# A change to a kernel

A Trainium2 kernel in raw Bass. Each change is traced through the code before it is run; then its result is given, and at the end why.

## The inputs

The reference program's inputs, by name, type and shape:

~~~text
L0_attn_a_x: float32 [16, 256, 128]
L0_attn_a_Wq: float32 [128, 128]
L0_attn_a_bq: float32 [128]
L0_attn_a_Wk: float32 [128, 128]
L0_attn_a_bk: float32 [128]
L0_attn_a_Wv: float32 [128, 128]
L0_attn_a_bv: float32 [128]
L0_attn_a_W1: float32 [128, 128]
L0_attn_a_b1: float32 [128]
L0_attn_a_W2: float32 [512, 128]
L0_attn_a_b2: float32 [512]
L0_attn_a_W3: float32 [128, 512]
L0_attn_a_b3: float32 [128]
L0_attn_b_Wq: float32 [128, 128]
L0_attn_b_bq: float32 [128]
L0_attn_b_Wk: float32 [2, 128, 128]
L0_attn_b_bk: float32 [2, 128]
L0_attn_b_Wv: float32 [2, 128, 128]
L0_attn_b_bv: float32 [2, 128]
L0_attn_b_Wo: float32 [128, 128]
L0_attn_b_bo: float32 [128]
L0_attn_b_ln_g: float32 [128]
L0_attn_b_ln_b: float32 [128]
L0_ffn_router_w: float32 [8, 128]
L0_ffn_w1: float32 [8, 512, 128]
L0_ffn_w2: float32 [8, 128, 512]
L1_attn_a_in_proj_w: float32 [512, 128]
L1_attn_a_conv_w: float32 [256, 1, 4]
L1_attn_a_x_proj_w: float32 [96, 256]
L1_attn_a_dt_proj_w: float32 [256, 64]
L1_attn_a_dt_proj_b: float32 [256]
L1_attn_a_A_log: float32 [256, 16]
L1_attn_a_D: float32 [256]
L1_attn_a_out_proj_w: float32 [128, 256]
L1_attn_b_W_qkv: float32 [128, 384]
L1_attn_b_W_proj: float32 [128, 128]
L1_attn_b_b_proj: float32 [128]
L1_attn_b_lambda_q1: float32 [4]
L1_attn_b_lambda_k1: float32 [4]
L1_attn_b_lambda_q2: float32 [4]
L1_attn_b_lambda_k2: float32 [4]
L1_attn_b_subln_w: float32 [8]
L1_ffn_Wg: float32 [128, 8]
L1_ffn_W1: float32 [8, 128, 256]
L1_ffn_W2: float32 [8, 256, 128]
L2_attn_a_W_in: float32 [512, 128]
L2_attn_a_W_x: float32 [34, 256]
L2_attn_a_W_dt: float32 [256, 1]
L2_attn_a_b_dt: float32 [256]
L2_attn_a_A_log: float32 [256, 16]
L2_attn_a_B_bias: float32 [16]
L2_attn_a_C_bias: float32 [16]
L2_attn_a_B_norm_w: float32 [16]
L2_attn_a_C_norm_w: float32 [16]
L2_attn_a_rope_freqs: float32 [8]
L2_attn_a_D: float32 [256]
L2_attn_a_W_out: float32 [128, 256]
L2_attn_b_W_Q: float32 [128, 1024]
L2_attn_b_W_K: float32 [128, 1024]
L2_attn_b_W_V: float32 [128, 1024]
L2_attn_b_gn_weight: float32 [128]
L2_attn_b_gn_bias: float32 [128]
L2_ffn_signatures_raw: float32 [64, 128]
L2_ffn_knot_values: float32 [8]
L2_ffn_temperature: float32 [1]
L2_ffn_compress_w1: float32 [128, 32]
L2_ffn_compress_b1: float32 [32]
L2_ffn_compress_w2: float32 [32, 2]
L2_ffn_compress_b2: float32 [2]
L2_ffn_spline_w1: float32 [64, 2, 16]
L2_ffn_spline_b1: float32 [64, 16]
L2_ffn_spline_w2: float32 [64, 16, 1]
L2_ffn_spline_b2: float32 [64, 1]
L2_ffn_directions: float32 [64, 128]
L2_ffn_norm_gamma: float32 [128]
L2_ffn_norm_beta: float32 [128]
L2_ffn_output_scale: float32 [1]
L3_attn_a_q_w: float32 [128, 128]
L3_attn_a_kv_w: float32 [16, 128]
L3_attn_a_proj_w: float32 [128, 128]
L3_attn_a_proj_b: float32 [128]
L3_attn_b_Wq: float32 [128, 128]
L3_attn_b_bq: float32 [128]
L3_attn_b_Wk: float32 [128, 128]
L3_attn_b_bk: float32 [128]
L3_attn_b_Wv: float32 [128, 128]
L3_attn_b_bv: float32 [128]
L3_attn_b_Wo: float32 [128, 128]
L3_attn_b_bo: float32 [128]
L3_attn_b_g1: float32 [128]
L3_attn_b_be1: float32 [128]
L3_attn_b_W1: float32 [128, 512]
L3_attn_b_b1: float32 [512]
L3_attn_b_W2: float32 [512, 128]
L3_attn_b_b2: float32 [128]
L3_attn_b_g2: float32 [128]
L3_attn_b_be2: float32 [128]
L3_ffn_router_w: float32 [8, 128]
L3_ffn_router_b: float32 [8]
L3_ffn_w1: float32 [8, 1024, 128]
L3_ffn_b1: float32 [8, 1024]
L3_ffn_w2: float32 [8, 128, 512]
L3_ffn_b2: float32 [8, 128]
~~~

## The kernel

This version passes the check below. Parts that the changes do not touch are left out, as marked.

~~~python
from contextlib import ExitStack
import numpy as np
import concourse.bass as bass
from concourse import mybir
F32 = mybir.dt.float32
BF16 = mybir.dt.bfloat16
U32 = mybir.dt.uint32
I32 = mybir.dt.int32
ALU = mybir.AluOpType
ACT = mybir.ActivationFunctionType
AX = mybir.AxisListType
P = 128
BATCH, SEQ, D = 16, 256, 128
TOKENS = BATCH * SEQ
TILES = TOKENS // P
GT = 4
GROUP = GT * P
# ... lines 18 to 21 left out
class Scope:
# ... lines 23 to 30 left out
    def sb(self, name, shape, dt=F32):
        return self.stack.enter_context(self.nc.sbuf_tensor(f"{self.name}_{name}", shape, dt))
# ... lines 33 to 36 left out
    def two_ps(self, name, shape):
        return [self.ps(f"{name}{m}", shape) for m in range(2)]
    def sem(self, name):
        self.sems.append(self.stack.enter_context(self.nc.semaphore(f"{self.name}_{name}")))
        return self.sems[-1]
    def clear(self):
        for sem in self.sems:
# ... lines 44 to 56 left out
def flat(ap):
    return ap.rearrange("p a n -> p (a n)")
def tile(buf, t):
    return flat(buf[:, bass.ds(t, 1), :])
def load_first(nc, k):
    NT, NC = 64, 8
    NS = NC + NT
    PART = TILES // 4
    with Scope(nc, "load") as s:
        ident_loaded, sig_loaded = s.sem("ident_loaded"), s.sem("sig_loaded")
        x_loaded = [s.sem(f"x_loaded{i}") for i in range(4)]
        raw, q, low = s.sb("raw", [P, NT]), s.sb("q", [P, NT]), s.sb("low", [P, NT])
        block = s.block()
        @block.sync
        def _(sp):
            sp.dma_start(raw[:], k.dram["L2f_sig"]).then_inc(sig_loaded, 16)
            for i in range(4):
                some = slice(i * PART, (i + 1) * PART)
# ... lines 75 to 114 left out
        for first in range(0, 24, fill_tiles):
# ... lines 116 to 141 left out
def layer_norm(nc, k, name, project=None, n_out=0, loads=(), store_rows=False):
    with Scope(nc, name) as s:
# ... lines 144 to 151 left out
        turned = [s.ps(f"turned{i}", [P, GROUP]) for i in range(3)]
# ... lines 153 to 159 left out
        def _(sp):
            for buf, src, loaded in loads:
                sp.dma_start(buf, src).then_inc(loaded, 16)
            if store_rows:
                rows = k.rows_x[0:TOKENS, :].rearrange("(p t) d -> p t d", t=TILES)
                for h in range(2):
                    sp.wait_ge(rows_ready, (h + 1) * GROUPS // 2)
                    half = slice(h * TILES // 2, (h + 1) * TILES // 2)
                    sp.dma_start(rows[:, half, :], k.XN[:, half, :]).then_inc(k.rows_stored, 16)
        @block.vector
        def _(dve):
# ... lines 171 to 173 left out
            def find_moments(c):
                some = slice(*chunks[c])
# ... lines 176 to 185 left out
                nc.vector.tensor_tensor(rstd[:, some], rstd[:, some], half_gap[:, some], ALU.add).then_inc(moments, 1)
            def invert(c):
                some = slice(*chunks[c])
# ... lines 189 to 247 left out
        def _(act):
            def root(c):
                act.wait_ge(moments, c + 1)
                nc.scalar.activation(rstd[:, slice(*chunks[c])], rstd[:, slice(*chunks[c])], ACT.Sqrt).then_inc(ready, 1)
# ... lines 252 to 257 left out
            for g in range(GROUPS):
                act.wait_ge(turned_ready, g + 1)
                nc.scalar.copy(k.XNT[:, g * GROUP:(g + 1) * GROUP], turned[g % 3][:]).then_inc(cols_ready, 1)
# ... lines 261 to 339 left out
def sparse_experts(nc, k, name, consts, choices, up_chunks, chunks, gated=False):
    HT = TILES // 2
    per_group = 10 if choices == 2 else 12
    NH = -(-(choices * HT + 7) // per_group) * per_group
    NT, NG = 2 * NH, 2 * NH // per_group
    UP = up_chunks * P
    before, carry, carry8, steps, tile_no = (consts[f"c_{n}"] for n in ("before", "carry16", "carry8", "steps", "tile_no"))
    with Scope(nc, name) as s:
        mask, incl, pos = s.sb("mask", [P, 2, 8, HT]), s.sb("incl", [P, 2, 8, HT]), s.sb("pos", [P, 2, 8, HT])
        reach, tiles, ends, base = s.sb("reach", [P, 16, HT]), s.sb("tiles", [P, 16]), s.sb("ends", [P, 16]), s.sb("base", [P, 16])
        high, low, total = s.sb("high", [P, TILES]), s.sb("low", [P, TILES]), s.sb("total", [P, TILES])
        slots = s.sb("slots", [P, 2, TILES], U32)
        own = s.sb("own", [P, 2, NH, 7])
        expert, expert_no = s.sb("expert", [P, NT]), s.sb("expert_no", [P, NT], U32)
        hit, gates = s.sb("hit", [P, 2, HT, 8]), s.sb("gates", [P, 2, TILES])
        grouped = lambda buf: buf.rearrange("p (j d) -> p j d", d=D)
        xin = [grouped(k.XNT[:, i * 12 * D:(i * 12 + per_group) * D]) for i in range(2)]
        yout = [grouped(flat(buf[:])[:, 0:per_group * D]) for buf in (k.LOG, k.PICK)]
        back = s.sb("back", [P, 8, D])
        xt = [s.sb(f"xt{i}", [P, P]) for i in range(3)]
        own_w1 = [s.sb(f"own_w1{i}", [P, UP]) for i in range(3)]
        W = chunks * P
        hid = [s.sb(f"hid{i}", [P, chunks, P]) for i in range(3)]
        if gated:
            biases = k.bufs["L3_ffn_b1"]
            gates_t, spread = s.sb("gates_t", [P, 2, P]), s.sb("spread", [P, HT, D])
# ... lines 366 to 368 left out
        turned, down = s.two_ps("turned", [P, P]), s.two_ps("down", [P, D])
# ... lines 370 to 374 left out
        masked, ranked, slots_ready, experts_ready = (s.sem(n) for n in ("masked", "ranked", "slots_ready", "experts_ready"))
# ... lines 376 to 378 left out
        landed = [[s.sem(f"landed{i}{part}") for part in range(2)] for i in range(2)]
        kept = [s.sem(f"kept{i}") for i in range(2)]
        turned_up, xt_ready, w1_ready, up_ready, shifted, silu_ready, hid_ready, down_ready, y_ready, added = (s.sem(n) for n in (
            "turned_up", "xt_ready", "w1_ready", "up_ready", "shifted", "silu_ready", "hid_ready", "down_ready", "y_ready", "added"))
        s.sems.append(consts["landed"])
# ... lines 384 to 390 left out
        def take_w1(engine, copy, j):
            first = engine.value_load(expert_no[0:1, j:j + 1], min_val=0, max_val=7) * UP
            since(engine, up_ready, j - 2)
            copy(own_w1[j % 3][:], w1[:, bass.ds(first, UP)]).then_inc(w1_ready, 1)
# ... lines 395 to 399 left out
        def _(dve):
            nc.vector.tensor_copy(mask[:], k.KEEP[:].rearrange("p (h t) e -> p h e t", h=2)).then_inc(masked, 1)
            dve.wait_ge(consts["landed"], consts["loads"])
            dve.wait_ge(ranked, 1)
            before_ps, tile_ps = ranks
# ... lines 405 to 442 left out
            nc.vector.tensor_copy(expert_no[:], expert[:]).then_inc(experts_ready, 1)
# ... lines 444 to 455 left out
            def take_xt(j):
                dve.wait_ge(turned_up, j + 1)
                since(dve, up_ready, j - 2)
                nc.vector.tensor_copy(xt[j % 3][:], turned[j % 2][:]).then_inc(xt_ready, 1)
            def shift(j):
                first = nc.vector.value_load(expert_no[0:1, j:j + 1], min_val=0, max_val=7) * up_chunks
# ... lines 462 to 503 left out
        def _(act):
            def keep_y(j):
# ... lines 506 to 509 left out
                nc.scalar.copy(yout[g % 2][:, i, :], down[j % 2][:]).then_inc(y_ready, 1)
# ... lines 511 to 515 left out
            act.wait_ge(experts_ready, 1)
# ... lines 517 to 534 left out
        def _(pool):
# ... lines 536 to 548 left out
            for n in range(2 * choices * HT):
# ... lines 550 to 555 left out
                nc.gpsimd.indirect_dma_start(back[:, n % 8, :], None, k.slots_y[h][0:NH * P, :], bass.IndirectOffsetOnAxis(slots[:, c, t:t + 1], 0)).then_inc(returned[n % 8], 16)
        @block.sync
        def _(sp):
# ... lines 559 to 561 left out
            def load(g):
# ... lines 563 to 565 left out
                half = per_group // 2
                for part in range(2):
                    some = slice(part * half, (part + 1) * half)
                    sp.dma_start(xin[g % 2][:, some, :], rows(k.slots_x, g)[:, some, :]).then_inc(landed[g % 2][part], 16)
# ... lines 570 to 577 left out
        def _(pe):
            pe.wait_ge(consts["landed"], consts["loads"])
            pe.wait_ge(masked, 1)
            nc.tensor.matmul(ranks[0], before[:], mask[:].rearrange("p h e t -> p (h e t)"), start=True, stop=True)
            nc.tensor.matmul(ranks[1], k.ones[:], mask[:].rearrange("p h e t -> p (h e t)"), start=True, stop=True).then_inc(ranked, 1)
            if gated:
# ... lines 584 to 589 left out
                for g in range(GROUPS):
# ... lines 591 to 593 left out
                    nc.tensor.matmul(bias_ps[g % 4], gates_t[:, h, :], spread[:, q:q + GT, :], start=True, stop=True).then_inc(bias_up, 1)
                pe.wait_ge(bias_added, GROUPS)
            pe.wait_ge(experts_ready, 1)
            def turn(j):
                g, i = divmod(j, per_group)
                part, rest = divmod(i, per_group // 2)
                if rest == 0:
                    pe.wait_ge(landed[g % 2][part], 16 * (g // 2 + 1))
                since(pe, xt_ready, j - 1)
                nc.tensor.transpose(turned[j % 2][:], xin[g % 2][:, i, :], k.ident[:]).then_inc(turned_up, 1)
            def go_up(j):
                pe.wait_ge(xt_ready, j + 1)
# ... lines 606 to 614 left out
            def go_down(j):
                first = nc.tensor.value_load(expert_no[0:1, j:j + 1], min_val=0, max_val=7) * W
# ... lines 617 to 630 left out
                    go_down(j - 1)
def sorted_experts(nc, k, name, consts, up_chunks, chunks, gated=False):
    NT = 2 * TILES + 7
    PAIRS, SPAN = 2 * TILES, 8
    RING, LAG = 8, 6 if gated else 5
# ... lines 636 to 655 stand in the diff
        xt = [s.sb(f"xt{i}", [P, P]) for i in range(3)]
        own_w1 = [s.sb(f"own_w1{i}", [P, UP]) for i in range(3)]
        hid = [s.sb(f"hid{i}", [P, chunks, P]) for i in range(3)]
        if gated:
            biases = k.bufs["L3_ffn_b1"]
            EARLY = 3
            gates_t, spread = s.sb("gates_t", [P, 2, P]), s.sb("spread", [P, TILES // 2, D])
# ... lines 663 to 677 stand in the diff
        returned = [s.sem(f"returned{i}") for i in range(TILES // PIECE)]
        turned_up, xt_ready, w1_ready, up_ready, shifted, silu_ready, hid_ready, down_ready, y_ready = (s.sem(n) for n in (
            "turned_up", "xt_ready", "w1_ready", "up_ready", "shifted", "silu_ready", "hid_ready", "down_ready", "y_ready"))
        s.sems.append(consts["landed"])
        block = s.block()
        w1, w2 = k.up, k.down
# ... lines 684 to 688 left out
        def per_pair(ap, g, n):
            return ap[:, g * SPAN:(g + 1) * SPAN].rearrange("p (n a) -> p n a", a=1).to_broadcast([P, SPAN, n])
        def per_span(ap, n):
            return ap.rearrange("p (a n) -> p a n", a=1).to_broadcast([P, SPAN, n])
        @block.vector
        def _(dve):
            line = lambda buf: buf[:].rearrange("p e t -> p (e t)")
            by_token = pos[:].rearrange("p e t -> p t e")
            nc.vector.tensor_copy(mask[:], k.KEEP[:].rearrange("p t e -> p e t")).then_inc(masked, 1)
            dve.wait_ge(consts["landed"], consts["loads"])
            dve.wait_ge(ranked, 1)
# ... lines 700 to 712 left out
            nc.vector.scalar_tensor_tensor(out=pos[:], in0=base[:].rearrange("p (e a) -> p e a", a=1).to_broadcast([P, 8, TILES]),
                                           scalar=float(P), in1=pos[:], op0=ALU.mult, op1=ALU.add)
            dve.drain()
            nc.vector.tensor_tensor(pos[:], pos[:], mask[:], ALU.mult)
            dve.drain()
            nc.vector.tensor_reduce(slot[:, 1, :], by_token, AX.X, ALU.max)
            nc.vector.tensor_reduce(total[:], by_token, AX.X, ALU.add)
# ... lines 720 to 723 left out
            dve.drain()
            nc.vector.tensor_scalar(start[:], rounded[:], -STEP_OF_128, None, ALU.add)
            nc.vector.scalar_tensor_tensor(out=place[:], in0=rounded[:], scalar=-STEP_OF_128, in1=slot[:].rearrange("p c t -> p (c t)"),
                                           op0=ALU.add, op1=ALU.subtract)
            dve.drain()
# ... lines 729 to 736 stand in the diff
            nc.vector.tensor_reduce(expert[:], own[:], AX.X, ALU.add)
# ... lines 738 to 746 stand in the diff
            nc.vector.tensor_scalar(from_row[:], from_row[:], 1, None, ALU.logical_shift_right).then_inc(rows_known, 1)
            nc.vector.tensor_copy(to_row[:], row[:]).then_inc(rows_known, 1)
            for c in range(2):
                nc.vector.tensor_tensor(hit[:], by_token, per_tile(slot[:, c, :]), ALU.is_equal)
# ... lines 751 to 762 stand in the diff
                since(dve, silu_ready, j - 2)
                for n, (to, came) in enumerate(((shifted_b, up_b), (shifted_a, up))):
                    bias = biases[:, bass.ds(first + (1 - n) * chunks, chunks)].rearrange("p (c a) -> p c a", a=1).to_broadcast([P, chunks, P])
                    nc.vector.tensor_tensor(to[j % 3][:], came[j % 2][:], bias, ALU.add).then_inc(shifted, 1)
            def gate_hid(j):
                dve.wait_ge(silu_ready, j + 1)
                since(dve, down_ready, j - 2)
                nc.vector.tensor_tensor(hid[j % 3][:], silu[j % 3][:], shifted_b[j % 3][:], ALU.mult).then_inc(hid_ready, 1)
            def add_bias(g):
                dve.wait_ge(bias_kept, g + 1)
# ... lines 773 to 785 stand in the diff
                        dve.drain()
                if k.out is None:
                    for t in range(i * PIECE, (i + 1) * PIECE):
                        nc.vector.bn_stats(k.stats[:, t, :], k.X[:, t, :])
            take_xt(0)
# ... lines 791 to 800 left out
            if gated:
                gate_hid(NT - 1)
            dve.drain()
            for i in range(TILES // PIECE):
                combine(i)
# ... lines 806 to 815 stand in the diff
            def take_w1(j):
                first = nc.scalar.value_load(expert_no[0:1, j:j + 1], min_val=0, max_val=7) * UP
                since(act, up_ready, j - 2)
                nc.scalar.copy(own_w1[j % 3][:], w1[:, bass.ds(first, UP)]).then_inc(w1_ready, 1)
            def keep_y(j):
                act.wait_ge(down_ready, j + 1)
# ... lines 822 to 833 stand in the diff
                    keep_bias(g)
            for g in range(PAIRS // SPAN):
                scale(g)
            act.wait_ge(experts_ready, 1)
            take_w1(0)
# ... lines 839 to 842 left out
            for j in range(NT):
# ... lines 844 to 849 left out
                else:
                    act.wait_ge(up_ready, j + 1)
                    since(act, down_ready, j - 2)
                    nc.scalar.activation(hid[j % 3][:], up[j % 2][:], ACT.Gelu).then_inc(hid_ready, 1)
                if j > 1:
# ... lines 855 to 860 stand in the diff
                since(pool, turned_up, j - RING + 1)
                nc.gpsimd.indirect_dma_start(xin[j % RING], None, k.rows_x[:, :],
                                             bass.IndirectOffsetOnAxis(from_row[:, j:j + 1], 0)).then_inc(gathered[j % RING], 16)
            def scatter(j):
                pool.wait_ge(y_ready, j + 1)
# ... lines 866 to 873 left out
            pool.wait_ge(rows_known, 1)
            for j in range(NT):
                gather(j)
                if j == LAG:
                    pool.wait_ge(rows_known, 2)
# ... lines 879 to 883 left out
        def _(sp):
            for i in range(RING):
                sp.wait_ge(scattered[i], 16 * (moved[i] + len(range(i, NT, RING))))
            for i in range(TILES // PIECE):
                h, first = divmod(i * PIECE, TILES // 2)
                src = k.rows_y[0:2 * TOKENS, :].rearrange("(p t c) d -> p t c d", t=TILES, c=2)
                sp.dma_start(both[h][:, first:first + PIECE, :, :], src[:, i * PIECE:(i + 1) * PIECE, :, :]).then_inc(returned[i], 16)
            if k.out is not None:
                for i in range(TILES // PIECE):
                    sp.wait_ge(finished, i + 1)
                    sp.dma_start(k.out[:, i * PIECE:(i + 1) * PIECE, :], k.X[:, i * PIECE:(i + 1) * PIECE, :]).then_inc(k.stored, 16)
                sp.wait_ge(k.stored, 16 * (TILES // PIECE))
        @block.tensor
        def _(pe):
            def add_up(g):
                if g >= 4:
                    pe.wait_ge(bias_kept, g - 3)
                h, q = divmod(g * GT, TILES // 2)
# ... lines 902 to 923 stand in the diff
                    add_up(g)
                pe.wait_ge(bias_kept, GROUPS)
            pe.wait_ge(experts_ready, 1)
# ... lines 927 to 933 stand in the diff
                if gated:
                    since(pe, shifted, 2 * (j - 1))
                else:
                    since(pe, hid_ready, j - 1)
                for c in range(up_chunks):
                    out = (up, up_b)[c // chunks][j % 2]
                    last = nc.tensor.matmul(out[:, c % chunks, :], own_w1[j % 3][:, c * P:(c + 1) * P], xt[j % 3][:], start=True, stop=True)
                last.then_inc(up_ready, 1)
            def go_down(j):
                first = nc.tensor.value_load(expert_no[0:1, j:j + 1], min_val=0, max_val=7) * W
                pe.wait_ge(hid_ready, j + 1)
                since(pe, y_ready, j - 1)
                for c in range(chunks):
                    last = nc.tensor.matmul(down[j % 2][:, 0:D], hid[j % 3][:, c, :], w2[:, bass.ds(first + c * D, D)], start=(c == 0), stop=(c == chunks - 1))
# ... lines 948 to 953 left out
                    turn(j + 2)
                if j + 1 < NT:
                    go_up(j + 1)
                if j > 0:
                    go_down(j - 1)
# ... lines 959 to 965 stand in the diff
def sparse_consts(nc, k, s):
    landed = s.sem("consts_landed")
    shapes = [("c_before", [P, P]), ("c_carry16", [P, 256]), ("c_carry8", [P, 16]), ("c_steps", [P, 16]), ("c_tile_no", [P, 40])]
    bufs = {n: s.sb(n, shape) for n, shape in shapes}
    bufs["landed"], bufs["loads"] = landed, 16 * len(shapes)
    return bufs, [(bufs[n][:], k.dram[n], landed) for n, _ in shapes]
def l0_ffn(nc, k, name):
    with Scope(nc, name) as s:
        consts, loads = sorted_consts(nc, k, s)
        layer_norm(nc, k, name + "_ln", k.bufs["L0_ffn_router"], 8, loads=loads, store_rows=True)
        softmax8(nc, k, name + "_gate", False)
        sorted_experts(nc, k, name + "_ffn", consts, 4, 4)
def l3_ffn(nc, k, name):
    with Scope(nc, name) as s:
        consts, loads = sorted_consts(nc, k, s)
# ... lines 981 to 983 left out
def claim_by_capacity(nc, k, name):
    cap = TOKENS // 8
    BITS = 30
    with Scope(nc, name) as s:
        before, carry, weight = s.sb("before", [P, P]), s.sb("carry", [P, 8 * TILES]), s.sb("weight", [P, 8, TILES])
        p = s.sb("p", [P, 8, TILES])
        floor, cand, bits = s.sb("floor", [P, 8], U32), s.sb("cand", [P, 4], U32), s.sb("bits", [P, BITS // 2, 4], U32)
        best, taken, counts, reach = s.sb("best", [P, 1]), s.sb("taken", [P, 4]), s.sb("counts", [P, 4]), s.sb("reach", [P, 3, 256])
        turned, same, lines = s.sb("turned", [P, 256]), s.sb("same", [P, P]), s.sb("lines", [8, P])
        cmp, tie = s.sb("cmp", [P, 8, TILES]), s.sb("tie", [P, 8, TILES])
        rank, claim, q = s.sb("rank", [P, 8, TILES]), s.sb("claim", [P, 8, TILES]), s.sb("q", [P, 8, TILES])
        some, count, room = s.sb("some", [P, TILES]), s.sb("count", [P, 8]), s.sb("room", [P, 8])
        totals, total = s.ps("totals", [P, 4]), s.ps("total", [P, 8])
        turned_ps, floors_ps = s.ps("turned_ps", [P, 256]), s.ps("floors_ps", [P, 8])
        ties_before, ties_tile = s.ps("ties_before", [P, 8 * TILES]), s.ps("ties_tile", [P, 8 * TILES])
        loaded, counted, totalled = s.sem("loaded"), s.sem("counted"), s.sem("totalled")
        tied, ranked = s.sem("tied"), s.sem("ranked")
        turned_up, lined, floored = (s.sem(n) for n in ("turned_up", "lined", "floored"))
# ... lines 1002 to 1009 left out
        def _(sp):
            sp.dma_start(same[:], k.dram["c_same_expert"]).then_inc(loaded, 16)
            sp.dma_start(before[:], k.dram["c_before"]).then_inc(loaded, 16)
            sp.dma_start(carry[:], k.dram["c_not_first_tile"]).then_inc(loaded, 16)
            sp.dma_start(weight[:].rearrange("p e t -> p (e t)"), k.dram["c_early_first"]).then_inc(loaded, 16)
        @block.vector
        def _(dve):
# ... lines 1017 to 1021 left out
            dve.wait_ge(turned_up, 1)
# ... lines 1023 to 1035 left out
            nc.vector.tensor_copy(lines[:], best[0:8, 0:1].to_broadcast([8, P])).then_inc(lined, 1)
# ... lines 1037 to 1043 left out
            nc.vector.tensor_reduce(count[:], claim[:], AX.X, ALU.add).then_inc(tied, 1)
            dve.wait_ge(loaded, 64)
            dve.wait_ge(ranked, 1)
# ... lines 1047 to 1083 left out
        def _(pe):
            for h in range(2):
                last = nc.tensor.transpose(turned_ps[:, h * P:(h + 1) * P], k.GATE[:, h * 16:(h + 1) * 16, :].rearrange("p t e -> p (t e)"), k.ident[:])
            last.then_inc(turned_up, 1)
# ... lines 1088 to 1091 left out
            pe.wait_ge(lined, 1)
            nc.tensor.transpose(floors_ps[:], lines[:], k.ident[0:8, 0:8]).then_inc(floored, 1)
# ... lines 1094 to 1097 left out
            nc.tensor.matmul(ties_tile[:], k.ones[:], ties, start=True, stop=True).then_inc(ranked, 1)
def l1_ffn(nc, k, name):
    with Scope(nc, name) as s:
        consts, loads = sparse_consts(nc, k, s)
# ... lines 1102 to 1114 left out
def l0_attn_a(nc, k, name):
    PAIRS = BATCH // 2
    with Scope(nc, name) as s:
# ... lines 1118 to 1134 left out
        rooted, unit, turned, qk_ready = s.sem("rooted"), s.sem("unit"), s.sem("turned"), s.sem("qk_ready")
# ... lines 1136 to 1151 left out
        def _(pe):
# ... lines 1153 to 1158 left out
            def turn(u, m):
# ... lines 1160 to 1163 left out
                last.then_inc(turned, 1)
# ... lines 1165 to 1225 left out
        def _(act):
            def keep_x(u, m):
                nc.scalar.copy(xg[m][:], k.XNT[:, bass.ds(u * SEQ, SEQ)]).then_inc(xg_ready, 1)
# ... lines 1229 to 1231 left out
            def keep_qk(u, m):
                act.wait_ge(turned, u + 1)
# ... lines 1234 to 1268 left out
        def _(dve):
            def add_bias(u, m):
# ... lines 1271 to 1276 left out
                nc.vector.tensor_reduce(norm[m][:], sq[m][:].rearrange("p t (i d) -> p (t i) d", d=D), AX.X, ALU.add).then_inc(squared, 1)
            def scale(u, m):
# ... lines 1279 to 1314 left out
def l0_attn_b(nc, k, name):
    QK = 3 * D
    HD = 8
    PAIRS = BATCH // 2
    with Scope(nc, name) as s:
# ... lines 1320 to 1352 left out
        def _(pool):
            nc.gpsimd.memset(minus[:], -0.5)
            pool.drain()
            with pool.Fori(0, PAIRS) as pair:
                for m in range(2):
                    pool.wait_ge(var_ready, pair * 2 + (m + 1))
                    nc.gpsimd.tensor_tensor(rstd[m][:], rstd[m][:], minus[:], ALU.pow).then_inc(rstd_ready, 1)
        @block.tensor
        def _(pe):
            def project(u, m):
                pe.wait_ge(xg_ready, u + 1)
                since(pe, biased, u)
                for t in range(TPB):
                    xt = xg[m][:, t * P:(t + 1) * P]
# ... lines 1367 to 1417 left out
        def _(act):
            def keep_x(u, m):
                nc.scalar.copy(xg[m][:], k.XNT[:, bass.ds(u * SEQ, SEQ)]).then_inc(xg_ready, 1)
# ... lines 1421 to 1450 left out
        def _(dve):
# ... lines 1452 to 1465 left out
            def scale(u, m):
# ... lines 1467 to 1519 left out
def l3_attn_b(nc, k, name):
    HD, CH = 8, 4
    PAIRS = BATCH // 2
    with Scope(nc, name) as s:
# ... lines 1524 to 1535 left out
        rows, at, hid = s.two("rows", [P, TPB, D]), s.two("at", [P, SEQ]), s.two("hid", [P, CH, SEQ])
# ... lines 1537 to 1771 left out
def l3_attn_a(nc, k, name):
    H, HD, WIN = 16, 8, 32
# ... lines 1774 to 1791 left out
        exped, turned, pt_ready, o_up, o_ready = s.sem("exped"), s.sem("turned"), s.sem("pt_ready"), s.sem("o_up"), s.sem("o_ready")
# ... lines 1793 to 1967 left out
ED, CHH, NST = 256, 2, 16
# ... lines 1969 to 1976 left out
        spare = [k.XN[:, i * CHH * GT:(i + 1) * CHH * GT, :].rearrange("p (i t) d -> p i (t d)", i=CHH) for i in range(4)]
# ... lines 1978 to 2007 left out
    def pe_state(self, pe, g, par, n, first, last_group, between, begun=False):
# ... lines 2009 to 2038 left out
        copy = nc.gpsimd.tensor_copy(rows, source)
# ... lines 2040 to 2091 left out
        raw, soft, y = s.sb("raw", [P, CHH, GROUP]), s.sb("soft", [P, CHH, GROUP]), s.sb("y", [P, CHH, GROUP])
# ... lines 2093 to 2333 left out
def l2_attn_a(nc, k, name):
# ... lines 2335 to 2339 left out
    BC, DT, LAM = 2 * NST, 32, 64
# ... lines 2341 to 2363 left out
        raw = s.sb("raw", [P, CHH, GROUP])
# ... lines 2365 to 2373 left out
        mean_up, root_ready, v_ready, turned, vt_ready = (s.sem(n) for n in ("mean_up", "root_ready", "v_ready", "turned", "vt_ready"))
# ... lines 2375 to 2740 left out
def l2_attn_b(nc, k, name):
    H, ROT = 8, 64
    HALF = ROT // 2
    PAIRS = H // 2
# ... lines 2745 to 2976 left out
def l2_ffn(nc, k, name):
    NT, NC, KN = 64, 8, 8
    NS = NC + NT
# ... lines 2980 to 2984 left out
        at = s.sb("at", [P, TILES * NS])
        over = [s.sb(f"over{i}", [P, TILES * NS]) for i in range(2)]
        gates = s.sb("gates", [P, TILES, NS])
        top, own, off = s.sb("top", [P, TILES]), s.sb("own", [P, TILES, NC]), s.sb("off", [P, TILES, NC])
# ... lines 2989 to 3056 left out
    with Scope(nc, name + "_mix") as s:
# ... lines 3058 to 3060 left out
        RING = 4
# ... lines 3062 to 3074 left out
        loaded, picked_ready, turned, pt_ready = s.sem("loaded"), s.sem("picked_ready"), s.sem("turned"), s.sem("pt_ready")
# ... lines 3076 to 3144 left out
        def _(dve):
            def over_tiles(ap):
                return ap[:].rearrange("p (a n) -> p a n", a=1).to_broadcast([P, PT, D])
            def mix(turn, half):
# ... lines 3149 to 3151 left out
                row, a = rows2_ps[half], sp[half]
# ... lines 3153 to 3200 left out
def l1_attn_b(nc, k, name):
    H, HD, VD, VC = 16, 4, 8, 32
    UNITS, RING, ROWS, NG = 2 * BATCH, 4, 36, 4
    FIRST_TOP, HALF = 61, 64
# ... lines 3205 to 3208 left out
    with Scope(nc, name) as s:
# ... lines 3210 to 3215 left out
        spare = [buf for buf in (*[k.up[:, c:c + 256] for c in range(2048, 8192, 256)], *[k.down[:, c:c + 256] for c in range(2048, 4096, 256)],
# ... lines 3217 to 3238 left out
        landed = [s.sem(f"landed{i}") for i in range(RING)]
# ... lines 3240 to 3242 left out
        o_up, mixed_ready, turned, num_ready = s.sem("o_up"), s.sem("mixed_ready"), s.sem("turned"), s.sem("num_ready")
# ... lines 3244 to 3262 left out
        def _(sp):
            def store_parts(c):
# ... lines 3265 to 3267 left out
                for part, tiles in enumerate((hi, mid, lo)):
                    first, apart = ((part * 12, 4), (part * 4, 12))[x]
                    for r in range(3):
                        row = first + r * apart
                        dst = stacked[x][row:row + 4, :, g * GROUP:(g + 1) * GROUP].rearrange("d j t -> j d t")
                        sp.dma_start(dst, tiles[c]).then_inc(stored[g], 16)
            def load(u):
                b, i = divmod(u, 2)
                for rows, buf in zip(stacked, (qr[u % RING], kr[u % RING])):
                    for par in range(2):
                        src = rows[:, i * H + par:(i + 1) * H:2, b * SEQ:(b + 1) * SEQ]
                        sp.dma_start(buf[par * 64:par * 64 + ROWS, :, :], src).then_inc(landed[u % RING], 16)
            def insert_tops(u):
                sp.wait_ge(t_lo_ready, u + 1)
                for part, tiles in enumerate((t_hi, t_mid, t_lo)):
                    for par in range(2):
                        row = par * 64 + FIRST_TOP + part
                        sp.dma_start(qr[u % RING][row:row + 1, :, :], tiles[par * 8:par * 8 + 8, :]).then_inc(tops_in[u % 2], 16)
# ... lines 3286 to 3310 left out
        def _(pe):
# ... lines 3312 to 3324 left out
            def max_maps(turn, n, m):
                if m == 0:
                    pe.wait_ge(landed[n], turn * 64 + 64)
# ... lines 3328 to 3360 left out
            def turn_mixed(turn, n, c):
# ... lines 3362 to 3364 left out
                last.then_inc(turned, 1)
# ... lines 3366 to 3382 left out
            def step(turn, n):
                u, b = turn * RING + n, turn * 2 + n // 2
                before, one_on, two_on = after(turn, n, -1), after(turn, n, 1), after(turn, n, 2)
# ... lines 3386 to 3450 left out
        def _(act):
            act.wait_ge(consts_ready, 1)
            nc.scalar.activation(lam[:], lam[:], ACT.Exp).then_inc(exped, 1)
            for c, (g, x) in enumerate(PREP):
                act.wait_ge(proj_up, c + 1)
                nc.scalar.copy(hi[c], flat(m_ps[c % 3][:])).then_inc(hi_ready, 1)
                if x == 1:
                    act.wait_ge(v_up, g + 1)
                    nc.scalar.copy(v[:, g * GT:(g + 1) * GT, :].rearrange("p t d -> p (t d)"), flat(s_ps[g % 3][:])).then_inc(v_kept, 1)
            def split_tops(turn, n):
                act.wait_ge(tops_up, turn * RING + (n + 1))
                nc.scalar.activation(t_neg[:], misc[0:H, 0, :], ACT.Copy, scale=-1.0).then_inc(t_neg_ready, 1)
# ... lines 3463 to 3465 left out
            def keep_num(turn, n, c):
                act.wait_ge(turned, (turn * RING + n) * NG + (c + 1))
# ... lines 3468 to 3472 left out
            def step(turn, n):
                u, b = turn * RING + n, turn * 2 + n // 2
                before, one_on = after(turn, n, -1), after(turn, n, 1)
                for h in range(H):
# ... lines 3477 to 3479 left out
                    nc.scalar.activation(e[h][:], s_ps[BANK[n * H + h]][:], ACT.Exp, scale=HD ** -0.5).then_inc(e_ready, 1)
# ... lines 3481 to 3570 left out
        def _(dve):
# ... lines 3572 to 3587 left out
            nc.vector.tensor_reduce(lam[:], prod[:], AX.X, ALU.add).then_inc(consts_ready, 1)
# ... lines 3589 to 3592 left out
            for c in range(len(PREP)):
                dve.wait_ge(hi_ready, c + 1)
                since(dve, lo_ready, c - 1)
                nc.vector.tensor_tensor(rest[c % 2], flat(m_ps[c % 3][:]), hi[c], ALU.subtract).then_inc(rest_ready, 1)
            def keep_max(turn, n, h):
                dve.wait_ge(m_up, (turn * RING + n) * H + (h + 1))
                nc.vector.tensor_reduce(top[n % 2][:, :, h % 2, h // 2], m_ps[BANK[n * H + h]][:], AX.X, ALU.max).then_inc(max_ready, 1)
# ... lines 3600 to 3636 left out
def layouts(inp):
# ... lines 3638 to 3648 left out
    o["c_own_tile"] = np.repeat(np.eye(P // 8, dtype=np.float32), 8, axis=0)
# ... lines 3650 to 3652 left out
    o["c_before"] = np.triu(np.ones((P, P), np.float32), 1)
    o["c_not_first_tile"] = np.broadcast_to((np.arange(8 * TILES) % TILES > 0).astype(np.float32), (P, 8 * TILES))
    o["c_carry16"] = np.broadcast_to((np.arange(256) % 16 > 0).astype(np.float32), (P, 256))
    o["c_carry8"] = np.broadcast_to((np.arange(16) % 8 > 0).astype(np.float32), (P, 16))
    o["c_steps"] = np.broadcast_to(P * np.arange(16, dtype=np.float32), (P, 16))
    o["c_tile_no"] = np.broadcast_to(np.arange(40, dtype=np.float32), (P, 40))
    o["c_steps32"] = np.broadcast_to(P * np.arange(TILES, dtype=np.float32), (P, TILES))
# ... lines 3660 to 3667 stand in the diff
    row = lambda v: np.tile(v, TPB).reshape(1, SEQ)
    spread = lambda v: np.broadcast_to(v, (P, v.shape[0]))
    col = lambda v: v.reshape(-1, P).T
    o["L0a_wqkv"] = np.concatenate([a["L0_attn_a_W" + n].T for n in "qkv"], axis=1)
    o["L0a_bqkv"] = spread(np.concatenate([a["L0_attn_a_b" + n] for n in "qkv"]))
    o["L0a_w1"], o["L0a_b1"] = a["L0_attn_a_W1"].T, col(a["L0_attn_a_b1"])
    o["L0a_w2"], o["L0a_b2"] = a["L0_attn_a_W2"].T, col(a["L0_attn_a_b2"])
    o["L0a_w3"], o["L0a_b3"] = rows128(a["L0_attn_a_W3"].T), row(a["L0_attn_a_b3"])
    o["L0b_w"] = np.concatenate([a["L0_attn_b_Wq"].T] + [a["L0_attn_b_W" + n][i].T for n in "kv" for i in range(2)], axis=1)
    o["L0b_b"] = spread(np.concatenate([a["L0_attn_b_bq"]] + [a["L0_attn_b_b" + n][i] for n in "kv" for i in range(2)]))
    o["L0b_wo"], o["L0b_bo"] = a["L0_attn_b_Wo"].T, row(a["L0_attn_b_bo"])
    o["L0b_g"], o["L0b_be"] = col(a["L0_attn_b_ln_g"]), col(a["L0_attn_b_ln_b"])
    o["L3b_w"] = np.concatenate([a["L3_attn_b_W" + n] for n in "qkv"], axis=1)
    o["L3b_b"] = spread(np.concatenate([a["L3_attn_b_b" + n] for n in "qkv"]))
# ... lines 3682 to 3701 left out
    both = lambda n: np.concatenate([a[f"L2_attn_a_{c}_{n}"][even_odd] for c in "BC"]).reshape(32, 1)
# ... lines 3703 to 3712 left out
    turned, passed = np.r_[0:64:2, 128:192:2, 1:64:2, 129:192:2], np.r_[64:128, 192:256]
# ... lines 3714 to 3767 left out
def build(nc, dram, out, plan):
    k = Core(nc, dram)
    with k.stack:
        k.X = k.keep("X", [P, TILES, D])
        k.XN = k.keep("XN", [P, TILES, D])
        k.XNT = k.keep("XNT", [P, TOKENS])
        k.LOG = k.keep("LOG", [P, TILES, 72])
        k.PICK = k.keep("PICK", [P, TILES, 64])
        k.SIG = k.keep("SIG", [P, 72])
        k.ones = k.keep("ones", [P, P])
        k.ones_row = k.keep("ones_row", [1, GROUP])
        k.GATE = k.keep("GATE", [P, TILES, 8])
# ... lines 3780 to 3782 left out
        k.ident = k.keep("c_ident", [P, P])
        k.up = k.keep("up", [P, max(dram[f"L{i}_ffn_w1"].shape[1] for i in (0, 1, 3))])
        k.down = k.keep("down", [P, max(dram[f"L{i}_ffn_w2"].shape[1] for i in (0, 1, 3))])
# ... lines 3786 to 3805 left out
        landed = None
        for n, step in enumerate(plan):
            if step in experts and landed != step:
                finish_expert_load(nc, k)
                landed = step
# ... lines 3811 to 3828 left out
~~~

## The check

Each version is built for the chip and then run in the instruction-level simulator with its race detector on. The run must end, and the outputs must be finite and agree with the reference within bounds. A version can fail by a data race, a semaphore race, a deadlock, NaN or inf, wrong values, a read of memory that it has not written, or a refusal by the build. The simulator fills memory that was never written with NaN and refuses most reads of bytes that still belong to an earlier tile.

## Change 1, to the kernel above

~~~diff
--- before.py
+++ after.py
@@ -636,20 +636,22 @@
     PIECE = 4
     STEP_OF_128 = 1.5 * 2.0 ** 30
     UP, W = up_chunks * P, chunks * P
-    before, carry, steps, tile_no, row_no, lane, tile_start, spare = (consts[f"c_{n}"] for n in (
-        "before", "not_first_tile", "steps32", "tile_no71", "row_no", "lane", "tile_start", "spare_row"))
-    spare_lane = consts["c_spare_lane"]
+    before, carry, steps, tile_no, pair_no, lane, tile_start, spare = (consts[f"c_{n}"] for n in (
+        "before", "not_first_tile", "steps32", "tile_no71", "pair_no", "lane", "tile_start", "spare_row"))
+    spare_lane, own_no = consts["c_spare_lane"], consts["c_own_no"]
     with Scope(nc, name) as s:
-        mask, incl, pos, reach = (s.sb(n, [P, 8, TILES]) for n in ("mask", "incl", "pos", "reach"))
+        incl, pos, reach = (s.sb(n, [P, 8, TILES]) for n in ("incl", "pos", "reach"))
+        mask = s.sb("mask", [P, 8, TILES], BF16)
         tiles, ends, base = s.sb("tiles", [P, 8]), s.sb("ends", [P, 8]), s.sb("base", [P, 8])
         total, slot, place, start = s.sb("total", [P, TILES]), s.sb("slot", [P, 2, TILES]), s.sb("place", [P, PAIRS]), s.sb("start", [P, PAIRS])
         rounded = s.sb("rounded", [P, PAIRS])
-        pad, row = s.sb("pad", [P, NT]), s.sb("row", [P, NT])
+        pad, row, number = s.sb("pad", [P, NT]), s.sb("row", [P, NT]), s.sb("number", [P, NT])
         to_row, from_row = s.sb("to_row", [P, NT], U32), s.sb("from_row", [P, NT], U32)
         own, expert, expert_no = s.sb("own", [P, NT, 7]), s.sb("expert", [P, NT]), s.sb("expert_no", [P, NT], U32)
         hit, gates = s.sb("hit", [P, TILES, 8]), s.sb("gates", [P, 2, TILES])
-        in_place = [k.XNT[:, i * SPAN * P:(i + 1) * SPAN * P].rearrange("p (n q) -> p n q", q=P) for i in range(4)]
-        in_tile = [flat(k.LOG[:])[:, i * SPAN * NT:(i + 1) * SPAN * NT].rearrange("p (n j) -> p n j", j=NT) for i in range(4)]
+        in_place = [k.XNT[:, i * SPAN * P // 2:(i + 1) * SPAN * P // 2].bitcast(BF16).rearrange("p (n q) -> p n q", q=P) for i in range(4)]
+        in_tile = [flat(k.LOG[:])[:, i * SPAN * NT:(i + 1) * SPAN * NT].bitcast(BF16).rearrange("p (n v j) -> p n v j", v=2, j=NT) for i in range(4)]
+        before16, ones16 = s.sb("before16", [P, P], BF16), s.sb("ones16", [P, P], BF16)
         xin = [k.XNT[:, i * D:(i + 1) * D] for i in range(RING)]
         yout = [flat(k.PICK[:])[:, i * D:(i + 1) * D] for i in range(RING)]
         both = [buf.rearrange("p (t c d) -> p t c d", c=2, d=D) for buf in (flat(k.XN[:]), k.XNT[:])]
@@ -663,15 +665,16 @@
             gates_up, gates_turned, spread_ready = s.sem("gates_up"), s.sem("gates_turned"), s.sem("spread_ready")
             bias_up, bias_kept = s.sem("bias_up"), s.sem("bias_kept")
             shifted_a, shifted_b, silu = ([s.sb(f"{n}{i}", [P, chunks, P]) for i in range(3)] for n in ("shifted_a", "shifted_b", "silu"))
-        turned, down = s.two_ps("turned", [P, P]), s.two_ps("down", [P, 2 * P])
+        turned_ps, down = s.two_ps("turned", [P, 2 * P]), s.two_ps("down", [P, 2 * P])
+        turned = [b[:, 0:P] for b in turned_ps]
         up = s.two_ps("up", [P, chunks, P])
         up_b = s.two_ps("up_b", [P, chunks, P]) if gated else None
         bias_ps = [flat(b[:]).rearrange("p (t d) -> p t d", d=D) for b in up + up_b] if gated else None
         before_ps, tile_ps = down[0][:], down[1][:]
-        inverse = turned[0][:, 0:NT]
-        finished = s.sem("finished")
-        masked, ranked, hot, scaled, placed, rows_known, experts_ready = (s.sem(n) for n in (
-            "masked", "ranked", "hot", "scaled", "placed", "rows_known", "experts_ready"))
+        inverse = turned_ps[0][:, 0:2 * NT]
+        finished, gates_known, weighted = s.sem("finished"), s.sem("gates_known"), s.sem("weighted")
+        masked, ranked, cast, hot, lined, scaled, placed, rows_known, experts_ready = (s.sem(n) for n in (
+            "masked", "ranked", "cast", "hot", "lined", "scaled", "placed", "rows_known", "experts_ready"))
         gathered, scattered = k.rows_gathered, k.rows_scattered
         moved = [k.sorted_stages * len(range(i, NT, RING)) for i in range(RING)]
         k.sorted_stages += 1
@@ -729,8 +732,10 @@
             for g in range(PAIRS // SPAN):
                 if g >= 4:
                     dve.wait_ge(placed, g - 3)
-                nc.vector.tensor_tensor(in_tile[g % 4], per_pair(start[:], g, NT), per_span(tile_start[:], NT), ALU.is_equal).then_inc(hot, 1)
-                nc.vector.tensor_tensor(in_place[g % 4], per_pair(place[:], g, P), per_span(lane[:], P), ALU.is_equal).then_inc(hot, 1)
+                nc.vector.tensor_tensor(in_tile[g % 4][:, :, 0, :], per_pair(start[:], g, NT), per_span(tile_start[:], NT), ALU.is_equal).then_inc(hot, 1)
+                nc.vector.tensor_tensor(in_place[g % 4], per_pair(place[:], g, P), per_span(lane[:], P), ALU.is_equal)
+                half = slice(SPAN // 2, SPAN)
+                nc.vector.tensor_tensor(in_tile[g % 4][:, half, 1, :], in_tile[g % 4][:, half, 0, :], per_pair(pair_no[:], g, NT)[:, half, :], ALU.mult).then_inc(lined, 1)
             last_tile = ends[:].rearrange("p (a e) -> p a e", a=1)[:, :, 0:7].to_broadcast([P, NT, 7])
             nc.vector.tensor_tensor(own[:], last_tile, tile_no[:].rearrange("p (j e) -> p j e", e=1).to_broadcast([P, NT, 7]), ALU.is_le)
             dve.drain()
@@ -738,9 +743,12 @@
             dve.drain()
             nc.vector.tensor_copy(expert_no[:], expert[:]).then_inc(experts_ready, 1)
             dve.wait_ge(placed, PAIRS // SPAN)
-            nc.vector.scalar_tensor_tensor(out=pad[:], in0=inverse, scalar=0.0, in1=spare[:], op0=ALU.is_equal, op1=ALU.mult)
-            dve.drain()
-            nc.vector.scalar_tensor_tensor(out=row[:], in0=inverse, scalar=-1.0, in1=pad[:], op0=ALU.add, op1=ALU.add)
+            nc.vector.scalar_tensor_tensor(out=pad[:], in0=inverse[:, NT:2 * NT], scalar=0.0, in1=spare[:], op0=ALU.is_equal, op1=ALU.mult)
+            nc.vector.tensor_scalar(number[:], inverse[:, 0:NT], float(2 * TILES), -1.0, ALU.mult, ALU.add)
+            dve.drain()
+            nc.vector.tensor_tensor(pad[:], pad[:], number[:], ALU.add)
+            dve.drain()
+            nc.vector.tensor_tensor(row[:], inverse[:, NT:2 * NT], pad[:], ALU.add)
             dve.drain()
             nc.vector.tensor_scalar(from_row[:], row[:], spare_lane[:, 0:1], None, ALU.min)
             dve.drain()
@@ -751,12 +759,12 @@
                 dve.drain()
                 nc.vector.tensor_tensor(hit[:], hit[:], k.GATE[:], ALU.mult)
                 dve.drain()
-                nc.vector.tensor_reduce(gates[:, c, :], hit[:], AX.X, ALU.add)
+                nc.vector.tensor_reduce(gates[:, c, :], hit[:], AX.X, ALU.add).then_inc(gates_known, 1)
                 dve.drain()
             def take_xt(j):
                 dve.wait_ge(turned_up, j + 1)
                 since(dve, up_ready, j - 2)
-                nc.vector.tensor_copy(xt[j % 3][:], turned[j % 2][:]).then_inc(xt_ready, 1)
+                nc.vector.tensor_copy(xt[j % 3][:], turned[j % 2]).then_inc(xt_ready, 1)
             def shift(j):
                 first = nc.vector.value_load(expert_no[0:1, j:j + 1], min_val=0, max_val=7) * up_chunks
                 dve.wait_ge(up_ready, j + 1)
@@ -773,13 +781,11 @@
                 some = k.X[:, g * GT:(g + 1) * GT, :]
                 nc.vector.tensor_tensor(some, some, k.XN[:, g * GT:(g + 1) * GT, :], ALU.add)
             def combine(i):
-                dve.wait_ge(returned[i], 16)
+                some = slice(i * PIECE, (i + 1) * PIECE)
                 h, first = divmod(i * PIECE, TILES // 2)
                 for c in range(2):
-                    for t in range(PIECE):
-                        at = i * PIECE + t
-                        last = nc.vector.scalar_tensor_tensor(out=k.X[:, at, :], in0=both[h][:, first + t, c, :], scalar=gates[:, c, at:at + 1], in1=k.X[:, at, :],
-                                                              op0=ALU.mult, op1=ALU.add)
+                    dve.wait_ge(weighted, 2 * i + c + 1)
+                    last = nc.vector.tensor_tensor(k.X[:, some, :], k.X[:, some, :], both[h][:, first:first + PIECE, c, :], ALU.add)
                     if c == 1 and k.out is not None:
                         last.then_inc(finished, 1)
                     else:
@@ -806,10 +812,11 @@
         @block.scalar
         def _(act):
             def scale(g):
-                act.wait_ge(hot, 2 * g + 1)
-                for n in range(SPAN):
-                    last = nc.scalar.activation(in_tile[g % 4][:, n, :], in_tile[g % 4][:, n, :], ACT.Copy, scale=row_no[:, g * SPAN + n:g * SPAN + n + 1])
-                last.then_inc(scaled, 1)
+                act.wait_ge(hot, g + 1)
+                for n in range(SPAN // 2):
+                    nc.scalar.activation(in_tile[g % 4][:, n, 1, :], in_tile[g % 4][:, n, 0, :], ACT.Copy, scale=pair_no[:, g * SPAN + n:g * SPAN + n + 1])
+                act.wait_ge(lined, g + 1)
+                nc.scalar.activation(in_tile[g % 4][:, :, 0, :], in_tile[g % 4][:, :, 0, :], ACT.Copy, scale=own_no[:, 0:1]).then_inc(scaled, 1)
             def keep_bias(g):
                 act.wait_ge(bias_up, g + 1)
                 nc.scalar.copy(k.XN[:, g * GT:(g + 1) * GT, :], bias_ps[g % 4]).then_inc(bias_kept, 1)
@@ -822,12 +829,14 @@
                 if j >= RING:
                     act.wait_ge(scattered[j % RING], 16 * (moved[j % RING] + j // RING))
                 nc.scalar.copy(yout[j % RING], down[j % 2][:, 0:D]).then_inc(y_ready, 1)
+            act.wait_ge(consts["landed"], consts["loads"])
+            nc.scalar.copy(ones16[:], k.ones[:]).then_inc(cast, 1)
+            nc.scalar.copy(before16[:], before[:]).then_inc(cast, 1)
             nc.scalar.preload_act_table_set("silu_and_others" if gated else "gelu_and_others")
-            act.wait_ge(consts["landed"], consts["loads"])
             if gated:
                 act.wait_ge(gates_up, 1)
                 for h in range(2):
-                    last = nc.scalar.copy(gates_t[:, h, :], turned[h][:])
+                    last = nc.scalar.copy(gates_t[:, h, :], turned[h])
                 last.then_inc(gates_turned, 1)
                 act.wait_ge(k.rows_stored, 16 * k.stores)
                 for g in range(EARLY):
@@ -855,6 +864,15 @@
                     keep_y(j - 2)
             keep_y(NT - 2)
             keep_y(NT - 1)
+            act.wait_ge(gates_known, 2)
+            for i in range(TILES // PIECE):
+                act.wait_ge(returned[i], 16)
+                h, first = divmod(i * PIECE, TILES // 2)
+                for c in range(2):
+                    for t in range(PIECE):
+                        back = both[h][:, first + t, c, :]
+                        last = nc.scalar.activation(back, back, ACT.Copy, scale=gates[:, c, i * PIECE + t:i * PIECE + t + 1])
+                    last.then_inc(weighted, 1)
         @block.gpsimd
         def _(pool):
             def gather(j):
@@ -902,22 +920,23 @@
                 nc.tensor.matmul(bias_ps[g % 4], gates_t[:, h, :], spread[:, q:q + GT, :], start=True, stop=True).then_inc(bias_up, 1)
             pe.wait_ge(consts["landed"], consts["loads"])
             pe.wait_ge(masked, 1)
-            nc.tensor.matmul(before_ps, before[:], mask[:].rearrange("p e t -> p (e t)"), start=True, stop=True)
-            nc.tensor.matmul(tile_ps, k.ones[:], mask[:].rearrange("p e t -> p (e t)"), start=True, stop=True).then_inc(ranked, 1)
+            pe.wait_ge(cast, 2)
+            nc.tensor.matmul(before_ps, before16[:], mask[:].rearrange("p e t -> p (e t)"), start=True, stop=True)
+            nc.tensor.matmul(tile_ps, ones16[:], mask[:].rearrange("p e t -> p (e t)"), start=True, stop=True).then_inc(ranked, 1)
             if gated:
                 for h in range(2):
-                    last = nc.tensor.transpose(turned[h][:], k.GATE[:, h * 16:(h + 1) * 16, :].rearrange("p t e -> p (t e)"), k.ident[:])
+                    last = nc.tensor.transpose(turned[h], k.GATE[:, h * 16:(h + 1) * 16, :].rearrange("p t e -> p (t e)"), k.ident[:])
                 last.then_inc(gates_up, 1)
                 pe.wait_ge(gates_turned, 1)
                 pe.wait_ge(spread_ready, 1)
                 for g in range(EARLY):
                     add_up(g)
             for g in range(PAIRS // SPAN):
-                pe.wait_ge(hot, 2 * g + 2)
+                pe.wait_ge(lined, g + 1)
                 pe.wait_ge(scaled, g + 1)
                 for n in range(SPAN):
                     pair = g * SPAN + n
-                    last = nc.tensor.matmul(inverse, in_place[g % 4][:, n, :], in_tile[g % 4][:, n, :], start=(pair == 0), stop=(pair == PAIRS - 1))
+                    last = nc.tensor.matmul(inverse, in_place[g % 4][:, n, :], in_tile[g % 4][:, n, :, :].rearrange("p v j -> p (v j)"), start=(pair == 0), stop=(pair == PAIRS - 1))
                 last.then_inc(placed, 1)
             if gated:
                 for g in range(EARLY, GROUPS):
@@ -927,7 +946,7 @@
             def turn(j):
                 pe.wait_ge(gathered[j % RING], 16 * (moved[j % RING] + j // RING + 1))
                 since(pe, xt_ready, j - 1)
-                nc.tensor.transpose(turned[j % 2][:], xin[j % RING], k.ident[:]).then_inc(turned_up, 1)
+                nc.tensor.transpose(turned[j % 2], xin[j % RING], k.ident[:]).then_inc(turned_up, 1)
             def go_up(j):
                 pe.wait_ge(xt_ready, j + 1)
                 pe.wait_ge(w1_ready, j + 1)
@@ -959,7 +978,7 @@
 def sorted_consts(nc, k, s):
     landed = s.sem("consts_landed")
     shapes = [("c_before", [P, P]), ("c_not_first_tile", [P, 8 * TILES]), ("c_steps32", [P, TILES]), ("c_tile_no71", [P, 71]),
-              ("c_row_no", [P, 2 * TILES]), ("c_lane", [P, P]), ("c_tile_start", [P, 71]), ("c_spare_row", [P, 71]), ("c_spare_lane", [P, 1])]
+              ("c_pair_no", [P, 2 * TILES]), ("c_own_no", [P, 1]), ("c_lane", [P, P]), ("c_tile_start", [P, 71]), ("c_spare_row", [P, 71]), ("c_spare_lane", [P, 1])]
     bufs = {n: s.sb(n, shape) for n, shape in shapes}
     bufs["landed"], bufs["loads"] = landed, 16 * len(shapes)
     return bufs, [(bufs[n][:], k.dram[n], landed) for n, _ in shapes]
@@ -3660,8 +3679,8 @@
     o["c_tile_no71"] = np.broadcast_to(np.arange(71, dtype=np.float32), (P, 71))
     o["c_tile_start"] = P * o["c_tile_no71"]
     o["c_lane"] = np.broadcast_to(-np.arange(P, dtype=np.float32), (P, P))
-    own = TILES * np.arange(P, dtype=np.float32)[:, None] + np.arange(TILES, dtype=np.float32)
-    o["c_row_no"] = np.concatenate([2 * own + c + 1 for c in range(2)], axis=1)
+    o["c_own_no"] = np.arange(P, dtype=np.float32)[:, None]
+    o["c_pair_no"] = np.broadcast_to(np.concatenate([2 * np.arange(TILES, dtype=np.float32) + c + 1 for c in range(2)]), (P, 2 * TILES))
     o["c_spare_lane"] = 2 * TOKENS + 2 * np.arange(P, dtype=np.float32)[:, None]
     o["c_spare_row"] = o["c_spare_lane"] + 2 * P * o["c_tile_no71"] + 1
     o["c_early_first"] = np.broadcast_to(np.repeat(8 - np.arange(8, dtype=np.float32), TILES), (P, 8 * TILES))
~~~

### Trace

1. Hunks in order.
- Setup: `row_no` becomes `pair_no` plus `own_no`. `mask` becomes BF16, and `number`, `before16` and `ones16` are new. `in_place` and `in_tile` become BF16 views of XNT and LOG, `in_tile` with an axis v=2.
- PSUM: `turned_ps` is [P,256], `turned` holds its first 128 columns, and `inverse` is 142 columns wide. Semaphores `gates_known`, `weighted`, `cast` and `lined` are new.
- DVE pair loop: `hot` is raised once per group. A second-half product writes v=1 and raises `lined`.
- DVE row arithmetic: `row` is assembled from two halves of `inverse`.
- `gates_known` is raised. `combine` becomes two adds that wait on `weighted`.
- ACT: `scale` is split over n and v, casts come before the table preload, and a weighting loop is added at the end.
- PE: BF16 ranking, a wait on `lined`, and 142-column matmuls.
- Constants: `c_pair_no` and `c_own_no` are introduced.

2. Do the views fit? LOG holds 32*72 = 2304 fp32 per partition. One `in_tile` slot is 8*71 = 568 fp32, or 1136 BF16 = 8*2*71, and four slots end at 2272. One `in_place` slot is 512 fp32 = 1024 BF16 = 8*128, and four end at 2048 of 4096. Slots are disjoint and fully covered.

3. Do the PSUM shapes hold? `inverse` takes 142 fp32 = 568 bytes of a 1024-byte buffer, within one 2 KiB bank. With gating there are two each of `turned`, `down`, `up` and `up_b`, so at most eight banks even at one bank each. The helper `ps` is left out. If tensors were packed tightly, the old sizes 512+512+1024+1024 would have put the 2 KiB `up` across a bank edge, so one bank per tensor is the consistent reading. The growth costs nothing then.

4. Are the numbers exact? `own_no` is 0..127 and `pair_no` is 1..64, both exact in BF16, and the hot values are 0 or 1. One matching pair at partition p, time t and choice c gives `inverse[:, 0:NT]` = p and `inverse[:, NT:2*NT]` = 2t+c+1. Then `row` = 64p - 1 + 2t + c + 1 = 64p+2t+c. The old form gave 2(32p+t)+c+1-1, the same. An empty lane gives 0 - 1 + spare, also the same. For partition 0 the first half is 0, and the emptiness test uses the second half, which is at least 1. The values hold.

5. Is the row arithmetic legal and ordered? Each instruction has one PSUM input: `pad`, `number` and `row` each read one half of `inverse`. The Trainium skill's PSUM page permits at most one. `pad` and `number` are independent, then `dve.drain()`, the sum, `dve.drain()`, then `row`. Closed by those drains.

6. Are the ranking casts ready? ACT waits for `consts["landed"]`, then writes `ones16` and `before16`, each raising `cast`. PE has `pe.wait_ge(cast, 2)` before either matmul, and both operands are BF16. `mask` is written under `masked`. Its 0/1 values survive BF16. Lines 700 to 712 are left out.

7. The pair loop on DVE, g=0. First `in_tile[0][:, :, 0, :]` is written, raising `hot` to 1. Next `in_place[0]` is written. Next comes the instruction with source `in_tile[g % 4][:, half, 0, :]`, n = 4..7, and destination `in_tile[g % 4][:, half, 1, :]`, raising `lined` to 1. Its source is exactly what DVE wrote two instructions earlier. What orders that read after the write? There is no `dve.drain()` in the loop body, and DVE waits on neither `hot` nor anything raised by that write. At g=4 `dve.wait_ge(placed, 1)` concerns group 0 in the same slot and precedes the new write, so it does not order this group's read. At g=7 the wait is for 4, with the same effect. The pair is unordered in all eight groups.

8. Could queue order or the intervening write close it? The Trainium skill's Vector engine page says that the pipeline flush does not make a same-engine read-after-write safe. It also reports that one intervening DVE op removed the stale values measured. That is a measurement on silicon, not an ordering that a race detector must credit. The code itself treats the matter strictly: `combine` has a drain between its c=0 and c=1 parts, though in the version before the change four scalar_tensor_tensor instructions ran in each part. A further `dve.drain()` stands before the combine loop. The hazard stays open, with a data race as its natural report.

9. Can ACT and DVE collide on the slot? ACT waits `hot` g+1 and, for n=0..3, reads v=0 and writes v=1, while DVE writes v=1 for n=4..7, so the writes are disjoint. Both sides only read v=0. ACT then waits `lined` g+1 before scaling v=0 in place, so DVE's read is over. `scaled` is on the last ACT instruction in a strict FIFO. PE waits `lined` and `scaled`. `lined` comes after the `in_place` write on the same queue. Closed.

10. Does the slot chain deadlock? DVE for group 4 needs `placed` 1, PE for group 0 needs `lined` 1 and `scaled` 1, and ACT needs `hot` 1 and `lined` 1. All come from earlier instructions. `placed` ends at 8 and DVE waits 8. No cycle.

11. Is the final weighting ordered? `gates_known` reaches 2 after both reductions, and ACT waits for 2. For i=0, ACT waits `returned[0]` at 16, scales four tiles with c=0 and `weighted` becomes 1, then c=1 and 2. DVE waits 2i+c+1, so 1 and 2. For i=7 the waits are 15 and 16, and sixteen increments exist. ACT writes each `back` once, and DVE adds it only afterwards. The drain after c=0 stays for the X update. Closed.

12. Is `turned_ps[0]` shared safely in the gated form? PE transposes GATE into `turned[h]`, ACT copies both and raises `gates_turned`, and PE waits for it before the first inverse matmul. DVE's reads of `inverse` come before `take_xt(0)`, and PE's turns wait on `experts_ready`, with the lines near that unchanged apart from the operand name. `experts_ready` is raised before DVE reads `inverse`. Could `turn(0)` overwrite it? It needs `gathered[0]`, and Pool's gathers follow `rows_known`, raised after `row` was computed. Closed by `pool.wait_ge(rows_known, 1)`.

13. Weighing: shapes, values, casts, weighting and counts hold. One fault candidate remains, the product reading `in_tile[..., 0, :]` behind its own producer with no drain or wait, on every group and every schedule. The intervening `in_place` write is the only thing in its favour. The forecast is a data race on those SBUF bytes, with some room for a detector that takes queue order as enough.

Verdict before the run: it fails with a data race (chance of passing: 30 in 100).

### Result

The version failed with a data race.

~~~text
RaceCondition: Single-core race (core 0)
READ(LOG) without proper synchronization with prior op WRITE(LOG) which is DVE instruction #350, but this READ is only synchronized with DVE instructions through #349.
Prior Instruction I-1125 : DVE TensorTensor out=[dt.bfloat16@LOG_set:[[4608, 128], [142, 8], [1, 71]]] in=[dt.float32@s1_l0_ffn_ffn_start_set:[[64, 128], [1, 8], [0, 71]], dt.float32@s1_l0_ffn_c_tile_start_set:[[71, 128], [0, 8], [1, 71]]] op=AluOpType.is_equal  update:S[s1_l0_ffn_ffn_hot]++1
Current Instruction I-1127 : DVE TensorTensor out=[dt.bfloat16@LOG_set+639:[[4608, 128], [142, 4], [1, 71]]] in=[dt.bfloat16@LOG_set+568:[[4608, 128], [142, 4], [1, 71]], dt.float32@s1_l0_ffn_c_pair_no_set+4:[[64, 128], [1, 4], [0, 71]]] op=AluOpType.mult  update:S[s1_l0_ffn_ffn_lined]++1
~~~

## Trying a fix

Step 7 found it: I-1127 reads LOG from +568, which DVE #350 (I-1125) wrote, while synchronized only through #349. A `dve.drain()` before the product supplies the missing order. A wait on `hot` would order that write alone; the drain also finishes the `in_place` write before `lined`.

~~~diff
--- before.py
+++ after.py
@@ -735,4 +735,5 @@
                 nc.vector.tensor_tensor(in_tile[g % 4][:, :, 0, :], per_pair(start[:], g, NT), per_span(tile_start[:], NT), ALU.is_equal).then_inc(hot, 1)
                 nc.vector.tensor_tensor(in_place[g % 4], per_pair(place[:], g, P), per_span(lane[:], P), ALU.is_equal)
+                dve.drain()
                 half = slice(SPAN // 2, SPAN)
                 nc.vector.tensor_tensor(in_tile[g % 4][:, half, 1, :], in_tile[g % 4][:, half, 0, :], per_pair(pair_no[:], g, NT)[:, half, :], ALU.mult).then_inc(lined, 1)
~~~

The drain completes both earlier writes of each group before the product reads `in_tile`, in all eight groups. It waits on no other engine, so it adds no deadlock, count or buffer. The remaining risk is a second fault that the early stop hid, in the BF16 matmuls, the new row arithmetic or the final weighting. Their printed orders and values hold, so a pass is likely. Chance of passing: 85 in 100.

The patched version failed with a data race.

~~~text
RaceCondition: Single-core race (core 0)
WRITE(LOG) without proper synchronization with prior op READ(LOG) which is Activation instruction #168, but this WRITE is only synchronized with Activation instructions through #167.
Prior Instruction I-1488 : ACT Activation wait:S[s1_l0_ffn_ffn_hot]>=1 out=[dt.bfloat16@LOG_set+71:[[4608, 128], [1, 71]]] in=[dt.bfloat16@LOG_set:[[4608, 128], [1, 71]], 0, dt.float32@s1_l0_ffn_c_pair_no_set:[[64, 128], [1, 1]], 0] func=ActivationFunctionType.Copy 
Current Instruction I-1493 : ACT Activation wait:S[s1_l0_ffn_ffn_lined]>=1 out=[dt.bfloat16@LOG_set:[[4608, 128], [142, 8], [1, 71]]] in=[dt.bfloat16@LOG_set:[[4608, 128], [142, 8], [1, 71]], 0, dt.float32@s1_l0_ffn_c_own_no_set:[[1, 128], [1, 1]], 0] func=ActivationFunctionType.Copy  update:S[s1_l0_ffn_ffn_scaled]++1
~~~

### A second try, on top of the first

The first fault is gone: the message no longer names the product, and a second fault that it hid shows. In `scale`, ACT I-1488 (#168, n=0) reads 71 elements of LOG from +0 as v=0 and writes v=1 from +71. I-1493 then scales all eight v=0 rows in place, synchronized with Activation only through #167. Its wait on `lined` ends the DVE product's read, not ACT's own four; the in-place line set this off. Step 9 closed the slot by that wait and overlooked these reads. A repair that keeps the in-place write must finish them before it. An `act.drain()` in front covers n=0..3 at once and in every group. The weighting loop touches each `back` once and needs none.

~~~diff
--- before.py
+++ after.py
@@ -817,4 +817,5 @@
                 for n in range(SPAN // 2):
                     nc.scalar.activation(in_tile[g % 4][:, n, 1, :], in_tile[g % 4][:, n, 0, :], ACT.Copy, scale=pair_no[:, g * SPAN + n:g * SPAN + n + 1])
+                act.drain()
                 act.wait_ge(lined, g + 1)
                 nc.scalar.activation(in_tile[g % 4][:, :, 0, :], in_tile[g % 4][:, :, 0, :], ACT.Copy, scale=own_no[:, 0:1]).then_inc(scaled, 1)
~~~

The drain ends the four reads of v=0 before the in-place write, and also their v=1 writes before `scaled` is raised. It precedes the wait on `lined`, which DVE raises without needing ACT in that group, so no cycle arises. Reuse of a slot stays behind `placed`. The risk left is a third hidden fault in the row arithmetic, the weighting or the gated form, whose printed drains and waits appear complete. Chance of passing: 84 in 100.

The patched version passed the check.

The pass bears out both faults and both drains as the cure; the patched version was not run on a chip. The first try's list of places for a second fault was false: it left out `scale`, where the fault was. Its drain also holds the product behind the `in_place` write, which the race did not ask for. The change is kept whole.

## Why change 1 failed

The rule that decides both faults comes from the messages: on DVE and on ACT, queue order alone does not count as order for the checker. They show it for a read after a write on DVE and for a write after a read on ACT.

Before the change, DVE only produced both arrays, and ACT scaled `in_tile` after `act.wait_ge(hot, 2 * g + 1)`. Each of its activations in a group read and wrote its own n, so within a group none overwrote what another had read.

The Trainium skill's PSUM page says a drain waits for the engine to go fully idle, so each drain supplies real order.

Harm on a chip is unclear. The Vector engine page says the automatic flush does not make a same-engine read after write safe, yet its measured stale reads vanished with one intervening DVE op, and the `in_place` write is one. Neither this pair nor ACT's was run on a chip.

The trace in hindsight. The forecast was right, and by a real cause. Step 7 decided it: it found the read behind its own producer with "no `dve.drain()` in the loop body", and ruled out `placed`. One phrase there is false: the source is not "exactly what DVE wrote two instructions earlier". The write covers n = 0..7 and the product reads only n = 4..7, half of it.

Step 8 weighed the intervening op correctly. The result settles its doubt for the checker, but not for the chip.

Step 9 wrongly ended in "Closed": it set ACT against DVE and left out ACT against itself. So step 13's "One fault candidate remains" was false as well; the second run showed another.

Step 3 rested on the left-out `ps`, and step 6 left lines 700 to 712 unread. The patched version passes with both unchanged.

To carry over. When a change makes an engine read what it wrote itself a few instructions before, or overwrite what it has just read, look between the two for a drain, or for a semaphore wait that cannot pass until the first is done. A wait that does not depend on the first is not enough: `act.wait_ge(lined, g + 1)` stood between ACT's reads and its write. An unrelated VectorE instruction in between did not satisfy the race detector here, and neither did ScalarE's queue order.
